# A change to a kernel

A Trainium2 kernel in Tile for eight cores. Each change is traced through the code before it is run; then its result is given, and at the end why.

## The inputs

From the reference program:

~~~python
kernel_name = 'mk_vit_tower_postln_d1_tok_img2048_r4_3fd0f7'
~~~

The reference program's inputs, by name, type and shape, before any split over the cores:

~~~text
x: bfloat16 [16, 256, 64, 2]
L0_tok_log_dt: bfloat16 [256]
L0_tok_log_w_real: bfloat16 [256, 64]
L0_tok_w_imag: bfloat16 [256, 64]
L0_attn_ln_w: bfloat16 [512]
L0_attn_ln_b: bfloat16 [512]
L0_attn_W_in: bfloat16 [512, 1536]
L0_attn_W_out: bfloat16 [512, 512]
L0_ffn_w1: bfloat16 [2048, 512]
L0_ffn_g1: bfloat16 [512]
L0_ffn_w2: bfloat16 [2048, 512]
L0_ffn_g2: bfloat16 [512]
L0_ffn_w3: bfloat16 [512, 2048]
L0_ffn_g3: bfloat16 [2048]
~~~

## The kernel

This version passes the check below. Parts that the changes do not touch are left out, as marked.

~~~python
import math
import numpy as np
import concourse.tile as tile
from concourse import bass, mybir
from concourse.libnrt import PhysicalAddress, get_dma_mask_from_physical, logical_to_physical_core_id
F32 = mybir.dt.float32
BF16 = mybir.dt.bfloat16
F16 = mybir.dt.float16
I16 = mybir.dt.int16
Act = mybir.ActivationFunctionType
Alu = mybir.AluOpType
AX = mybir.AxisListType
GROUPS = [list(range(8))]
ALL = ("core_a", "core_b", "hbm")
MAGIC = float(1.5 * 2**23)
HALF = 1536.0
TWO_PI = 6.283185
def input_shard_spec():
    return {
        "x": (None, ALL, None, None),
        "L0_tok_log_dt": (ALL,),
        "L0_tok_log_w_real": (ALL, None),
        "L0_tok_w_imag": (ALL, None),
        "L0_ffn_w1": (ALL, None),
        "L0_ffn_w2": (ALL, None),
        "L0_ffn_w3": (None, ALL),
    }
def _rope_tables():
    d = np.arange(128) % 32
    inv = np.where(d < 16, 10000.0 ** (-(2.0 * (d // 2)) / 16.0), 0.0)
    ang = inv[:, None] * np.arange(256)[None, :]
    return np.concatenate([np.cos(ang), np.sin(ang)], 1).astype(np.float32)
def _const_blob(bf):
    eye = np.eye(128, dtype=np.float32)
    rot = np.zeros((128, 128), np.float32)
# ... lines 36 to 47 left out
    return np.concatenate([blob, idh, idh2], 1)
def _block_diag(bf):
    m = np.zeros((98, 32, 128), np.float32)
    for r in range(3):
        for h in range(32):
            m[32 * r + h, h] = np.arange(128)
    m[96:] = 1.0
    return m.astype(bf)
def _small_consts():
    sm = np.zeros((128, 48), np.float32)
    sm[0::2, 0] = 1.0
    sm[1::2, 0] = -1.0
    sm[:, 1] = -0.5
    sm[:, 2] = 0.5
    sm[:, 4:8] = 128.0 * np.arange(4)
    sm[:, 8:12] = np.arange(4)
    sm[:32, 16:48] = np.eye(32)
    return sm
def kernel(tc: tile.TileContext, ins: dict, outs: list) -> None:
# ... lines 67 to 70 left out
    V, S, P, T = nc.vector, nc.scalar, nc.gpsimd, nc.tensor
# ... lines 72 to 79 left out
    with ExitStack() as ctx:
# ... lines 81 to 83 left out
        blob = const.tile([128, 6 * 128 + 512 + 256], BF16, name="blob")
        ident, ident2, nident, rot, swap, ones = (blob[:, i * 128 : (i + 1) * 128] for i in range(6))
# ... lines 86 to 88 left out
        sm = const.tile([128, 48], F32, name="sm")
# ... lines 90 to 96 left out
        ldh = sp.tile([96, 1], BF16, name="ldh")
        prm = sp.tile([96, 2, 64], BF16, name="prm")
        bd = sp.tile([98, 32, 128], BF16, name="bd")
        L = sp.tile([98, 2, 64, 2], BF16, name="L")
        xc = sp.tile([128, 4, 128], BF16, name="xc")
        wraw = wp.tile([128, 3, 1024], BF16, name="wraw")
        wabs = wp.tile([128, 1024], BF16, name="wabs")
        w16 = wp.tile([128, 3, 1024], F16, name="w16")
        wT = wp.tile([128, 3, 1024], BF16, name="wT")
        onesf = wp.tile([128, 128], F32, name="onesf")
# ... lines 107 to 121 left out
        win = wts.tile([128, 4, 1536], BF16, name="win")
        wout = wts.tile([128, 4, 512], BF16, name="wout")
        lnwb = const.tile([128, 2, 4], BF16, name="lnwb")
        lnwbf = const.tile([128, 2, 4], F32, name="lnwbf")
        g12 = const.tile([128, 2, 512], BF16, name="g12")
        g3 = const.tile([128, 2048], BF16, name="g3")
# ... lines 128 to 131 left out
        dth = sp.tile([96, 1], F32, name="dth")
        q4 = sp.tile([96, 4, 64], F32, name="q4")
        S.activation(dth[:], ldh[:], Act.Exp)
        S.activation(q4[:, 2, :], prm[:, 0, :], Act.Exp)
        tn = sp.tile([96, 2, 64], F32, name="tn")
# ... lines 137 to 140 left out
        q4d = sp.tile([32, 4, 64, 2], F32, name="q4d")
        P.tensor_copy(q4[:, 3, :], prm[:, 1, :])
        P.tensor_copy(q4d[:], q4[0:32].unsqueeze(3).to_broadcast([32, 4, 64, 2]))
        hi = sp.tile([96, 2, 64], BF16, name="hi")
        r1 = sp.tile([96, 2, 64], F32, name="r1")
        mid = sp.tile([96, 2, 64], BF16, name="mid")
        r2 = sp.tile([96, 2, 64], F32, name="r2")
# ... lines 148 to 154 left out
        pb = psa.tile([128, 4, 32], F32, name="pb", tag="tr", bufs=2)
        for k in range(4):
            T.transpose(pb[:, k, :], q4d[:, k].rearrange("h n p -> h (n p)"), sm[:32, 16:48])
        b4 = sp.tile([128, 4, 32], F32, name="b4")
        V.tensor_copy(b4[:], pb[:])
        arn, tr_, wrn, wi = (b4[:, k, :] for k in range(4))
        eA = sp.tile([128, 32], F32, name="eA")
        th = sp.tile([128, 32], F32, name="th")
        am = sp.tile([128, 4, 32], F32, name="am")
        pmag = sp.tile([128, 4, 32], F32, name="pmag")
# ... lines 165 to 169 left out
        sh = sp.tile([128, 32], F32, name="sh")
        sth = sp.tile([128, 32], F32, name="sth")
        t128 = sp.tile([128, 2, 32], F32, name="t128")
# ... lines 173 to 175 left out
        ya = sp.tile([128, 2, 4, 32], F32, name="ya")
# ... lines 177 to 179 left out
        pcs = sp.tile([128, 2, 4, 32], F32, name="pcs")
        sn = sp.tile([128, 32, 128], F16, name="sn")
        with tc.issue_after(last_exp.ins):
# ... lines 183 to 187 left out
            for q in range(8):
                pe = psa.tile([128, 512], F32, name="pe", tag="pe", bufs=4)
# ... lines 190 to 193 left out
        t12 = sp.tile([128, 2, 16, 32], F16, name="t12")
        pt = psa.tile([128, 512], BF16, name="pt", tag="tr", bufs=2)
# ... lines 196 to 198 left out
        t1n = sp.tile([128, 512], BF16, name="t1n")
        V.tensor_copy(t1n[:], pt[:])
        P.tensor_copy(flat(t12[:, 0]), t1n[:])
        pt2 = psa.tile([128, 512], F32, name="pt2", tag="tr", bufs=2)
        T.matmul(pt2[:], lhsT=swap, rhs=t1n[:], start=True, stop=True)
        V.tensor_copy(flat(t12[:, 1]), pt2[:])
        G = sp.tile([128, 8, 32], F32, name="G")
        Er, Ei, Gr, Gi, D, tm, tm2, em1 = (G[:, i, :] for i in range(8))
        P.tensor_tensor(D, wrn, wrn, op=Alu.mult)
        P.tensor_tensor(tm2, wi, wi, op=Alu.mult)
        P.tensor_tensor(D, D, tm2, op=Alu.add)
# ... lines 210 to 214 left out
        V.tensor_tensor(Gr, Ei, wi, op=Alu.mult)
        V.tensor_tensor(Er, em1, tm, op=Alu.subtract)
        V.tensor_tensor(Gi, Ei, wrn, op=Alu.mult)
        V.tensor_tensor(tm, Er, wrn, op=Alu.mult)
        V.tensor_tensor(tm2, Er, wi, op=Alu.mult)
        V.tensor_tensor(Gr, Gr, tm, op=Alu.subtract)
        V.tensor_tensor(Gi, Gi, tm2, op=Alu.add)
        V.scalar_tensor_tensor(Gr, Gr, 2.0, D, op0=Alu.mult, op1=Alu.mult)
        V.scalar_tensor_tensor(Gi, Gi, -2.0, D, op0=Alu.mult, op1=Alu.mult)
        P.tensor_tensor(pcs[:], pcs[:], pmag[:].unsqueeze(1).to_broadcast([128, 2, 4, 32]), op=Alu.mult)
        Wc = sp.tile([128, 2, 4, 32], F32, name="Wc")
        tw = sp.tile([128, 2, 4, 32], F32, name="tw")
        Wb = sp.tile([128, 2, 4, 32], F16, name="Wb")
# ... lines 228 to 235 left out
        Z = sp.tile([128, 2, 4, 16, 32], F16, name="Z")
# ... lines 237 to 240 left out
        E = sp.tile([128, 32, 128], F16, name="E")
        mag = sp.tile([128, 32, 128], F16, name="mag")
        send = sp.tile([128, 16, 4, 32], F16, name="send")
        for q in range(8):
            hs = slice(4 * q, 4 * q + 4)
            pm = psa.tile([128, 512], F32, name="pm", tag="pe", bufs=4)
# ... lines 247 to 251 left out
        for q in range(8):
            px = psa.tile([128, 4, 4, 16], F32, name="px", tag="px", bufs=2)
# ... lines 254 to 260 left out
            if q >= 4 and q % 2 == 0:
                with tc.issue_after(last_mag.ins):
                    last_acopy = S.copy(o_, i_)
            else:
                last_send = V.tensor_copy(o_, i_)
        xg = wts.tile([128, 8, 256], F16, name="xg")
        with tc.collective(replica_groups=GROUPS, shared_outs=[xg[:]], sems=1) as cc:
            (recv,) = cc.sems
            inc = cc.remote_dma_broadcast_einops(
# ... lines 270 to 273 left out
        wsum = wp.tile([128, 3], F32, name="wsum")
        wall = wp.tile([128, 8, 3], F32, name="wall")
        with tc.issue_after(last_send.ins):
            V.tensor_reduce(wsum[:, 2:3], wraw[:, 2, :], axis=AX.X, op=Alu.add, apply_absolute_value=True)
        with tc.issue_after(last_acopy.ins):
            for k in range(2):
                S.activation(wabs[:], wraw[:, k, :], Act.Abs, accum_out=wsum[:, k : k + 1])
        with tc.issue_after(last_send.ins):
            V.tensor_copy(lnwbf[:], lnwb[:])
        with tc.collective(replica_groups=GROUPS, shared_outs=[wall[:]], sems=1) as cc:
            (recv,) = cc.sems
            inc = cc.remote_dma_broadcast_einops(wall[:], wsum[:], remote_sem=recv, repeat="R p f -> S p R f")
            cc.wait_inc(recv, inc, acquire=[wall[:]])
        nc.sync.dma_start(out=g12[:, 0, :], in_=ins["L0_ffn_g1"][:].unsqueeze(0).to_broadcast([128, 512]))
        nc.sync.dma_start(out=g12[:, 1, :], in_=ins["L0_ffn_g2"][:].unsqueeze(0).to_broadcast([128, 512]))
        nc.sync.dma_start(out=g3[:], in_=ins["L0_ffn_g3"][:].unsqueeze(0).to_broadcast([128, 2048]))
        xv = xg[:].rearrange("p r (c a h) -> p r c a h", c=2, a=4)
        qz = ctx.enter_context(tc.sbuf_pool(name="qz", bufs=2, reuse_waits="tile"))
        att = ExitStack()
        ap_ = att.enter_context(tc.sbuf_pool(name="att", bufs=1, reuse_waits="tile"))
        aw = att.enter_context(tc.sbuf_pool(name="attw", bufs=2, reuse_waits="tile"))
        psb = ctx.enter_context(tc.psum_pool(name="psB", bufs=1, reuse_waits="tile"))
        def bank(shape, dt, name):
            return psb.tile(shape, dt, name=name, tag="bank", bufs=8)
        qbd = ap_.tile([128, 4, 2, 2, 4, 128], BF16, name="qbd")
        vt = ap_.tile([128, 4, 16, 33], BF16, name="vt")
        P.memset(vt[:, :, :, 32:33], 1.0)
        zero_q = lambda g: P.memset(qbd[:, g].rearrange("p b c h q -> p (b c h q)").bitcast(F32), 0.0)
        zero_q(0)
        xp = ap_.tile([128, 2, 4, 256], F16, name="xp")
        for c in range(2):
            for a in range(4):
                (S.copy if c else V.tensor_copy)(xp[:, c, a, :].rearrange("p (r h) -> p r h", r=8), xv[:, :, c, a, :])
        def x2_into(ps, tt_i, stop):
            c, half = divmod(tt_i, 2)
            for a in range(4):
                T.matmul(ps[:, a * 128 : (a + 1) * 128], lhsT=xp[:, c, a, 128 * half : 128 * half + 128],
                         rhs=idh2, start=(a == 0), stop=stop and a == 3, skip_group_check=True)
        def rstd_of(dst, var, eps, n=1):
            V.tensor_scalar(dst, var, eps, None, op0=Alu.add)
            P.tensor_tensor(dst, dst, mhalf if n == 1 else mhalf.to_broadcast([128, n]), op=Alu.pow)
        xnT = ap_.tile([128, 4, 512], BF16, name="xnT")
        px2s = []
        mv = ap_.tile([128, 4, 4], F32, name="mv")
        for i in range(4):
            px2 = bank([128, 512], F32, "px2")
            x2_into(px2, i, True)
            px2s.append(px2)
            st = aw.tile([128, 6], F32, name="st")
            V.bn_stats(st[:], px2[:])
# ... lines 324 to 328 left out
        wtot = wp.tile([128, 3], F32, name="wtot")
        V.tensor_reduce(wtot[:], wall[:].rearrange("p r k -> p k r"), axis=AX.X, op=Alu.add)
        ps_s = bank([128, 3], F32, "ps_s")
        T.matmul(ps_s[:], lhsT=onesf[:], rhs=wtot[:], start=True, stop=True)
        smean = small_p.tile([128, 3], F32, name="smean")
        V.tensor_scalar(smean[:], ps_s[:], 1.0 / (2048 * 512), None, op0=Alu.mult)
        thr = small_p.tile([128, 2, 3], F32, name="thr")
        V.tensor_scalar(thr[:, 0, :], smean[:], 1e-8, 2.0 * math.atanh(0.5), op0=Alu.add, op1=Alu.mult)
        V.reciprocal(thr[:, 1, :], thr[:, 0, :])
        lnp = small_p.tile([128, 2, 3], F32, name="lnp")
        S.activation(lnp[:, 0, :], smean[:], Act.Ln, bias=1.0, scale=1.0)
        S.activation(lnp[:, 1, :], smean[:], Act.Ln, bias=1.0, scale=-1.0)
        atn = small_p.tile([128, 3], F32, name="atn")
        V.tensor_tensor(atn[:], lnp[:, 0, :], lnp[:, 1, :], op=Alu.subtract)
        wall3 = wts.tile([128, 8, 3, 1024], BF16, name="wall3")
        w1T, w2T = (wall3[:, :, k, :].rearrange("p r (a f) -> p r a f", a=4) for k in range(2))
# ... lines 345 to 347 left out
        for c in range(2):
            ptr = [bank([128, 2, 256], BF16, f"ptr{a}") for a in range(2)]
            for half in range(2):
                i = 2 * c + half
                xn = aw.tile([128, 512], BF16, name="xn")
# ... lines 353 to 356 left out
                for a in range(4):
                    T.transpose(ptr[a // 2][:, a % 2, half * 128 : half * 128 + 128], xn[:, a * 128 : a * 128 + 128], ident)
            for a in range(4):
                if a % 2:
                    S.activation(xnT[:, a, c * 256 : c * 256 + 256], ptr[a // 2][:, a % 2, :], Act.Identity,
                                 bias=lnwbf[:, 1, a : a + 1], scale=lnwbf[:, 0, a : a + 1])
                else:
                    V.tensor_scalar(xnT[:, a, c * 256 : c * 256 + 256], ptr[a // 2][:, a % 2, :], lnwbf[:, 0, a : a + 1],
                                    lnwbf[:, 1, a : a + 1], op0=Alu.mult, op1=Alu.add)
        kk = ap_.tile([128, 4, 512], BF16, name="kk")
        ropeb = [r.unsqueeze(1).to_broadcast([128, 2, 256]) for r in rope]
        two = lambda ap: ap.rearrange("p (b s) -> p b s", b=2)
        def qk_tile(f):
            pq = bank([128, 512], F32, "pq")
            for a in range(4):
                T.matmul(pq[:], lhsT=win[:, a, f * 128 : (f + 1) * 128], rhs=xnT[:, a, :], start=a == 0, stop=a == 3)
            q0 = aw.tile([128, 512], BF16, name="q0")
            S.copy(q0[:], pq[:])
            return lambda: qk_rot(f, q0)
        def qk_rot(f, q0):
            pr = bank([128, 512], F32, "pr")
            T.matmul(pr[:], lhsT=rot, rhs=q0[:], start=True, stop=True)
            q1 = aw.tile([128, 512], BF16, name="q1")
            q2 = aw.tile([128, 512], BF16, name="q2")
            (V if f % 4 < 1 else P).tensor_tensor(two(q2[:]), two(q0[:]), ropeb[0], op=Alu.mult)
            V.tensor_tensor(two(q1[:]), two(pr[:]), ropeb[1], op=Alu.mult)
            if f >= 4:
                V.tensor_tensor(kk[:, f - 4, :], q1[:], q2[:], op=Alu.add)
            else:
                for h in range(4):
                    rs = slice(32 * h, 32 * h + 32)
                    V.tensor_tensor(qbd[rs, f, :, :, h, :].rearrange("p b c q -> p (b c) q"),
                                    q1[rs, :].rearrange("p (t q) -> p t q", t=4),
                                    q2[rs, :].rearrange("p (t q) -> p t q", t=4), op=Alu.add)
        ctxq = ap_.tile([128, 4, 512], BF16, name="ctxq")
        sc = 1.0 / math.sqrt(32.0)
        def ternary(k):
            V.tensor_scalar(w16[:, k, :], wraw[:, k, :], thr[:, 1, k : k + 1], HALF, op0=Alu.mult, op1=Alu.add)
            V.tensor_scalar(w16[:, k, :], w16[:, k, :], HALF - 1.0, HALF + 1.0, op0=Alu.max, op1=Alu.min)
            pw = bank([128, 1024], F16, "pw")
            nj, na = (2, 4) if k < 2 else (4, 2)
            for a in range(na):
                for j in range(nj):
                    T.transpose(pw[:, (a * nj + j) * 128 : (a * nj + j + 1) * 128],
                                w16[:, k, (j * na + a) * 128 : (j * na + a + 1) * 128], idh)
            S.activation(wT[:, k, :], pw[:], Act.Copy, bias=-HALF)
        units = [(b, g, qc) for b in range(2) for qc in range(2) for g in range(4)]
        mxs, pTs = {}, {}
        recs = ap_.tile([128, 16, 4, 1], F32, name="recs")
        keep = lambda name, shape, dt: [[qz.tile(shape, dt, name=f"{name}{w}_{i}", bufs=1) for w in range(2)] for i in range(4)]
        hg_all, xt_all = keep("hg", [128, 512], F32), keep("xt", [128, 4, 128], BF16)
        def stage_max(u):
            b, g, qc = units[u]
            mx = aw.tile([128, 4], BF16, name="mx", bufs=3)
            for hp in range(2):
                ps1 = bank([128, 2, 256], F32, "ps1")
                for j in range(2):
                    T.matmul(ps1[:, j, :], lhsT=qbd[:, g, b, qc, 2 * hp + j, :],
                             rhs=kk[:, g, b * 256 : b * 256 + 256], start=True, stop=True)
                V.tensor_reduce(mx[:, 2 * hp : 2 * hp + 2], ps1[:], axis=AX.X, op=Alu.max)
            mxs[u] = mx
        def stage_exp(u, shifted):
            b, g, qc = units[u]
            pTs[u] = []
            for kc in range(2):
                ps2 = bank([128, 4, 128], F32, "ps2")
                T.matmul(ps2[:].rearrange("p h q -> p (h q)"),
                         lhsT=kk[:, g, b * 256 + kc * 128 : b * 256 + kc * 128 + 128],
                         rhs=qbd[:, g, b, qc, :, :].rearrange("p h q -> p (h q)"), start=True, stop=not shifted,
                         skip_group_check=True)
                for h in range(4 if shifted else 0):
                    T.matmul(ps2[:, h, :], lhsT=mxs[u][:, h : h + 1].to_broadcast([128, 128]), rhs=nident,
                             start=False, stop=True, skip_group_check=True)
                p_ = aw.tile([128, 4, 128], BF16, name="pT", bufs=6)
                S.activation(p_[:], ps2[:], Act.Exp, scale=sc)
                pTs[u].append(p_)
        def stage_ctx(u):
            b, g, qc = units[u]
            pc = bank([128, 4, 33], F32, "pc")
            for h in range(4):
                for kc in range(2):
                    T.matmul(pc[:, h, :], lhsT=pTs[u][kc][:, h, :], rhs=vt[:, 2 * b + kc, 4 * g + h, :],
                             start=kc == 0, stop=kc == 1, skip_group_check=True)
            rec = recs[:, u]
            V.reciprocal(rec, pc[:, :, 32:33])
            V.tensor_tensor(ctxq[:, 2 * b + qc, g * 128 : (g + 1) * 128].rearrange("p (h d) -> p h d", h=4),
                            pc[:, :, 0:32], rec.to_broadcast([128, 4, 32]), op=Alu.mult)
        h1 = wts.tile([128, 4, 512], F32, name="h1")
        mv1 = small_p.tile([128, 4, 4], F32, name="mv1")
        scal = small_p.tile([128, 4, 40], F32, name="scal")
        state = [dict() for _ in range(4)]
        holds = []
        def project(i):
            pt_ = bank([128, 512], BF16, "ptc")
            for g in range(4):
                T.transpose(pt_[:, g * 128 : g * 128 + 128], ctxq[:, i, g * 128 : g * 128 + 128], ident)
            cT = aw.tile([128, 512], BF16, name="cT")
            S.copy(cT[:], pt_[:])
            return lambda: project2(i, cT)
        def project2(i, cT):
            po = bank([128, 512], F32, "po")
            x2_into(po, i, False)
            for g in range(4):
                T.matmul(po[:], lhsT=cT[:, g * 128 : g * 128 + 128], rhs=wout[:, g, :], start=False, stop=g == 3,
                         skip_group_check=True)
            st = aw.tile([128, 6], F32, name="st2")
            V.bn_stats(st[:], po[:])
            V.bn_aggr(mv1[:, i, 0:2], st[:])
            rstd_of(mv1[:, i, 2:3], mv1[:, i, 1:2], 1e-5)
            V.scalar_tensor_tensor(mv1[:, i, 3:4], mv1[:, i, 0:1], -1.0, mv1[:, i, 2:3], op0=Alu.mult, op1=Alu.mult)
            S.activation(h1[:, i, :], po[:], Act.Identity, bias=mv1[:, i, 3:4], scale=mv1[:, i, 2:3])
            col = lambda j, n=1: scal[:, i, j : j + n]
            V.tensor_scalar(col(0), mv1[:, i, 1:2], mv1[:, i, 2:3], mv1[:, i, 2:3], op0=Alu.mult, op1=Alu.mult)
            V.tensor_scalar(col(0), col(0), 1e-8, 1e-8, op0=Alu.add, op1=Alu.mult)
            P.tensor_tensor(col(0), col(0), phalf, op=Alu.pow)
            hgs = []
            for w in range(2):
                hg = hg_all[i][w]
                hold = (P if w else V).tensor_tensor(hg[:], h1[:, i, :], g12[:, w, :], op=Alu.mult)
                V.tensor_reduce(col(2 + w), hg[:], axis=AX.X, op=Alu.max, apply_absolute_value=True)
                hgs.append(hg)
            V.tensor_scalar(col(4, 2), col(2, 2), col(0), 1.0 / 127.0, op0=Alu.max, op1=Alu.mult)
            V.reciprocal(col(8, 2), col(4, 2))
            V.reciprocal(col(1), col(0))
            V.tensor_scalar(col(10, 2), col(4, 2), col(1), 0.5e-4, op0=Alu.mult, op1=Alu.mult)
            V.tensor_tensor(col(10, 2), col(10, 2), atn[:, 0:2], op=Alu.mult)
            V.tensor_tensor(col(22), col(11), col(11), op=Alu.mult)
            V.reciprocal(col(23), col(22))
            V.tensor_scalar(col(23), col(23), 1e-16, None, op0=Alu.mult)
            holds.append(hold)
            return lambda: quant_x2(i, hgs)
        def quant_x2(i, hgs):
            col = lambda j, n=1: scal[:, i, j : j + n]
            xqT = []
            for w in range(2):
                xq = qz.tile([128, 512], F16, name=f"xq{w}", bufs=1)
                V.tensor_scalar(xq[:], hgs[w][:], col(8 + w), HALF, op0=Alu.mult, op1=Alu.add)
                pt = bank([128, 512], F16, "ptq")
                for a in range(4):
                    T.transpose(pt[:, a * 128 : a * 128 + 128], xq[:, a * 128 : a * 128 + 128], idh)
                xt = xt_all[i][w]
                S.activation(xt[:].rearrange("p a t -> p (a t)"), pt[:], Act.Copy, bias=-HALF)
                xqT.append(xt)
            state[i].update(col=col, xqT=xqT)
        hhs, hg3s, hqs = {}, {}, {}
        def up(i, n):
            col, xqT = state[i]["col"], state[i]["xqT"]
            if i not in hhs:
                hhs[i] = fw1.tile([128, 2048], BF16, name="hh")
                hg3s[i] = fw1.tile([128, 2048], BF16, name="hg3")
            hh, hg3 = hhs[i], hg3s[i]
            ns = slice(n * 512, n * 512 + 512)
            pab = []
            for w, wt in enumerate((w1T, w2T)):
                p_ = bank([128, 512], F32, f"pu{w}")
                for a in range(4):
                    T.matmul(p_[:], lhsT=xqT[w][:, a, :], rhs=wt[:, 2 * n : 2 * n + 2, a, :], start=a == 0, stop=a == 3)
                pab.append(p_)
            sl = fw1.tile([128, 512], F32, name="sl", bufs=3)
            S.activation(sl[:], pab[0][:], Act.Silu, scale=col(10))
            V.tensor_tensor(hh[:, ns], sl[:], pab[1][:], op=Alu.mult)
            junk = fw1.tile([128, 512], BF16, name="junk", bufs=1)
            S.activation(junk[:], hh[:, ns], Act.Square, accum_out=col(12 + n))
            (V if n == 3 else P).tensor_tensor(hg3[:, ns], hh[:, ns], g3[:, ns], op=Alu.mult)
            V.tensor_reduce(col(16 + n), hg3[:, ns], axis=AX.X, op=Alu.max, apply_absolute_value=True)
        def v_tile(i):
            pv = bank([128, 512], F32, "pv")
            for a in range(4):
                T.matmul(pv[:], lhsT=xnT[:, a, i * 128 : (i + 1) * 128], rhs=win[:, a, 1024:1536], start=a == 0, stop=a == 3)
            S.copy(vt[:, i, :, 0:32], pv[:].rearrange("p (h d) -> p h d", d=32))
        proj, quant, rots = {}, {}, {}
        step = {
            "V": lambda i, n: v_tile(i),
            "K": lambda i, n: rots.update({i: qk_tile(i)}),
            "R": lambda i, n: rots.pop(i)(),
            "W": lambda i, n: ternary(i),
            "S": lambda i, n: stage_exp(10 * i + n, False),
            "C": lambda i, n: stage_ctx(10 * i + n),
            "P": lambda i, n: proj.update({i: project(i)}),
            "B": lambda i, n: quant.update({i: proj[i]()}),
            "Q": lambda i, n: quant[i](),
            "U": lambda i, n: up(i, n),
        }
        def run(plan):
            for p in plan.split():
                step[p[0]](int(p[1]), int(p[2]))
        run("K40 K00 V00 R40 W00 V10 R00 K50 K10 S00 R50 W10 R10 S04 C00 K60 K20 S01 R60 C04 W20 R20 S05 C01")
        with tc.collective(replica_groups=GROUPS, shared_outs=[wall3[:]], sems=1) as cc:
            d = wall3[:].rearrange("p r k f -> p r (k f)")
            inc = cc.remote_dma_broadcast_einops(d, wT[:].rearrange("p k f -> p (k f)"), remote_sem=cc.sems[0],
                                                 repeat="R p f -> S p R f")
            cc.wait_inc(cc.sems[0], inc, acquire=[wall3[:]])
        wtmp.close()
        fw1 = ctx.enter_context(tc.sbuf_pool(name="fw1", bufs=2, side="right", reuse_waits="tile"))
        run("K70 K30 S02 C05 R70 R30 S06 C02 V20 C06 V30 S03 S07 C03 P00 S08 C07 B00 P10 S09 C08 B10 S10 C09 S11 C10")
        run("S12 C11 P20 Q00 S13 C12 B20 Q10 S14 C13 S15 C14 U00 C15")
        okel = small_p.tile([128, 64], BF16, name="okel")
        oks = small_p.tile([128, 64], BF16, name="oks")
        flag = small_p.tile([128, 2], F32, name="flag")
        flagi = small_p.tile([128, 1], mybir.dt.int32, name="flagi")
        rall = recs[:].rearrange("p u h o -> p (u h o)")
        V.tensor_scalar(oks[:], rall, math.exp(60.0), None, op0=Alu.is_le)
        V.scalar_tensor_tensor(okel[:], rall, math.exp(-60.0), oks[:], op0=Alu.is_ge, op1=Alu.mult)
        pk = bank([128, 64], F32, "pk")
        T.matmul(pk[:], lhsT=ones, rhs=okel[:], start=True, stop=True)
        V.tensor_reduce(flag[:, 0:1], pk[:], axis=AX.X, op=Alu.add)
        V.tensor_scalar(flagi[:], flag[:, 0:1], 8192.0, None, op0=Alu.not_equal)
        run("U01")
        redo = nc.values_load(flagi[0:1, 0:1])
        with tc.If(redo != 0):
            for u in range(2):
                stage_max(u)
                stage_exp(u, True)
                stage_ctx(u)
        run("P30 U02 B30 Q20 U03")
        att.close()
        fw = ctx.enter_context(tc.sbuf_pool(name="ffw", bufs=2, reuse_waits="tile"))
        og = ctx.enter_context(tc.sbuf_pool(name="og", bufs=1))
        oall = og.tile([128, 8, 4, 512], BF16, name="oall")
        outv = out[:, :, :].rearrange("(r c) (k p) d -> p r (c k) d", r=8, k=2)
        def scales(i):
            col, hg3 = state[i]["col"], hg3s[i]
            V.tensor_reduce(col(20), col(12, 4), axis=AX.X, op=Alu.add)
            V.scalar_tensor_tensor(col(24), col(20), 1e-8 / 2048, col(23), op0=Alu.mult, op1=Alu.add)
            P.tensor_tensor(col(24), col(24), phalf, op=Alu.pow)
            V.tensor_reduce(col(21), col(16, 4), axis=AX.X, op=Alu.max)
            V.tensor_scalar(col(25), col(21), col(24), 1.0 / 127.0, op0=Alu.max, op1=Alu.mult)
            V.reciprocal(col(27), col(25))
            hq = fw.tile([128, 2048], F16, name="hq")
            hqs[i] = (hq, fw.tile([128, 16, 128], BF16, name="hqT", bufs=3))
            for u in range(2):
                V.tensor_scalar(hq[:, 1024 * u : 1024 * u + 1024], hg3[:, 1024 * u : 1024 * u + 1024], col(27), HALF,
                                op0=Alu.mult, op1=Alu.add)
            V.reciprocal(col(26), col(24))
            V.tensor_scalar(col(28), col(25), col(26), 0.5e-4, op0=Alu.mult, op1=Alu.mult)
            V.tensor_tensor(col(28), col(28), atn[:, 2:3], op=Alu.mult)
        def turn(i, u):
            hq, hqT = hqs[i]
            pt = bank([128, 1024], F16, "pth")
            for k in range(8):
                T.transpose(pt[:, k * 128 : k * 128 + 128], hq[:, (8 * u + k) * 128 : (8 * u + k + 1) * 128], idh)
            dst = hqT[:, 8 * u : 8 * u + 8, :].rearrange("p k t -> p (k t)")
            if i == 3 and u == 1:
                V.tensor_scalar(dst, pt[:], -HALF, None, op0=Alu.add)
            else:
                S.activation(dst, pt[:], Act.Copy, bias=-HALF)
        pys = {}
        def to_first(cc, i, zo):
            for arm in tc.SwitchCoreId([mybir.EngineType.Pool, mybir.EngineType.SP], n=512):
                rank = arm.logical % 8
                dst = logical_to_physical_core_id(arm.logical - rank, arm.node_id_4, trn_type="TRN2")
                free = get_dma_mask_from_physical(arm.pa.phys, dst)
                engines = [e for e in range(16) if free >> e & 1]
                pa = PhysicalAddress.from_phys(dst)
                cc.remote_dma(oall[:, rank, i, :], zo[:], remote_sem=cc.sems[i], pid=pa.pnc, routing_id=arm.pa.rid,
                              dma_engine_mask=sum(1 << e for e in engines[:8]))
                if rank == 0:
                    cc.wait_inc(cc.sems[i], 64, acquire=[oall[:, :, i, :]])
                    nc.sync.dma_start(out=outv[:, :, i, :], in_=oall[:, :, i, :])
        def down(i, u):
            col, hqT = state[i]["col"], hqs[i][1]
            if u == 0:
                pys[i] = bank([128, 512], F32, "py")
            py = pys[i]
            for k in range(8 * u, 8 * u + 8):
                T.matmul(py[:], lhsT=hqT[:, k, :], rhs=w3T[:, k // 2, k % 2, :], start=k == 0, stop=k == 15)
            if u == 0:
                return
            z = fw.tile([128, 512], F32, name="z")
            V.scalar_tensor_tensor(z[:], py[:], col(28), h1[:, i, :], op0=Alu.mult, op1=Alu.add)
            V.bn_stats(col(29, 6), z[:])
            V.bn_aggr(col(35, 2), col(29, 6))
            rstd_of(col(37), col(36), 1e-5)
            zo = fw.tile([128, 512], BF16, name="zo")
            V.tensor_scalar(zo[:], z[:], col(35), col(37), op0=Alu.subtract, op1=Alu.mult)
            if i < 1:
                inc = cc.remote_dma_broadcast_einops(oall[:, :, i, :], zo[:], remote_sem=cc.sems[i],
                                                     repeat="R p f -> S p R f")
                cc.wait_inc(cc.sems[i], inc, acquire=[oall[:, :, i, :]])
                nc.sync.dma_start(out=outv[:, :, i, :], in_=oall[:, :, i, :])
            else:
                to_first(cc, i, zo)
        plan = "S00 U10 U11 U12 T00 T01 U13 S10 D00 D01 Q30 U20 T10 T11 U21 U22 U23 S20 D10 D11 U30 T20 T21 "
        plan += "U31 U32 U33 S30 D20 D21 T30 T31 D30 D31"
        step = {"U": up, "S": lambda i, u: scales(i), "Q": lambda i, u: quant[i](), "T": turn, "D": down}
        with tc.collective(replica_groups=GROUPS, shared_outs=[oall[:, :, i, :] for i in range(4)], sems=4) as cc:
            for p in plan.split():
                step[p[0]](int(p[1]), int(p[2]))
~~~

## The check

Each version is built for the chip and then run in the instruction-level simulator with its race detector on. The run must end, and the outputs must be finite and agree with the reference within bounds. A version can fail by a data race, a semaphore race, a deadlock, NaN or inf, wrong values, a read of memory that it has not written, or a refusal by the build. The simulator fills memory that was never written with NaN and refuses most reads of bytes that still belong to an earlier tile. Tile gives a tile its slot at its first write; tiles of one tag take their slots in the order in which the code first writes them, while other ready work may be reordered; a deadlock over slots is found when the kernel is built.

## Change 1, to the kernel above

~~~diff
--- before.py
+++ after.py
@@ -293,11 +293,18 @@
         ap_ = att.enter_context(tc.sbuf_pool(name="att", bufs=1, reuse_waits="tile"))
         aw = att.enter_context(tc.sbuf_pool(name="attw", bufs=2, reuse_waits="tile"))
         psb = ctx.enter_context(tc.psum_pool(name="psB", bufs=1, reuse_waits="tile"))
+        spares = []
         def bank(shape, dt, name):
+            if spares:
+                spares.append(spares.pop(0))
+                n = math.prod(shape[1:])
+                dims = " ".join(f"d{i}" for i in range(1, len(shape)))
+                sizes = {f"d{i}": shape[i] for i in range(1, len(shape))}
+                return spares[-1][:].bitcast(dt)[:, 0:n].rearrange(f"p ({dims}) -> p {dims}", **sizes)
             return psb.tile(shape, dt, name=name, tag="bank", bufs=8)
         qbd = ap_.tile([128, 4, 2, 2, 4, 128], BF16, name="qbd")
-        vt = ap_.tile([128, 4, 16, 33], BF16, name="vt")
-        P.memset(vt[:, :, :, 32:33], 1.0)
+        vt = ap_.tile([128, 8, 2, 4, 33], BF16, name="vt")
+        P.memset(vt[:, :, :, :, 32:33], 1.0)
         zero_q = lambda g: P.memset(qbd[:, g].rearrange("p b c h q -> p (b c h q)").bitcast(F32), 0.0)
         zero_q(0)
         xp = ap_.tile([128, 2, 4, 256], F16, name="xp")
@@ -388,7 +395,7 @@
                     V.tensor_tensor(qbd[rs, f, :, :, h, :].rearrange("p b c q -> p (b c) q"),
                                     q1[rs, :].rearrange("p (t q) -> p t q", t=4),
                                     q2[rs, :].rearrange("p (t q) -> p t q", t=4), op=Alu.add)
-        ctxq = ap_.tile([128, 4, 512], BF16, name="ctxq")
+        ctxq = ap_.tile([128, 8, 2, 128], BF16, name="ctxq")
         sc = 1.0 / math.sqrt(32.0)
         def ternary(k):
             V.tensor_scalar(w16[:, k, :], wraw[:, k, :], thr[:, 1, k : k + 1], HALF, op0=Alu.mult, op1=Alu.add)
@@ -401,80 +408,99 @@
                                 w16[:, k, (j * na + a) * 128 : (j * na + a + 1) * 128], idh)
             S.activation(wT[:, k, :], pw[:], Act.Copy, bias=-HALF)
         units = [(b, g, qc) for b in range(2) for qc in range(2) for g in range(4)]
-        mxs, pTs = {}, {}
+        pTs = {}
         recs = ap_.tile([128, 16, 4, 1], F32, name="recs")
         keep = lambda name, shape, dt: [[qz.tile(shape, dt, name=f"{name}{w}_{i}", bufs=1) for w in range(2)] for i in range(4)]
         hg_all, xt_all = keep("hg", [128, 512], F32), keep("xt", [128, 4, 128], BF16)
-        def stage_max(u):
-            b, g, qc = units[u]
-            mx = aw.tile([128, 4], BF16, name="mx", bufs=3)
-            for hp in range(2):
-                ps1 = bank([128, 2, 256], F32, "ps1")
-                for j in range(2):
-                    T.matmul(ps1[:, j, :], lhsT=qbd[:, g, b, qc, 2 * hp + j, :],
-                             rhs=kk[:, g, b * 256 : b * 256 + 256], start=True, stop=True)
-                V.tensor_reduce(mx[:, 2 * hp : 2 * hp + 2], ps1[:], axis=AX.X, op=Alu.max)
-            mxs[u] = mx
-        def stage_exp(u, shifted):
+        def stage_exp(u):
             b, g, qc = units[u]
             pTs[u] = []
             for kc in range(2):
                 ps2 = bank([128, 4, 128], F32, "ps2")
                 T.matmul(ps2[:].rearrange("p h q -> p (h q)"),
                          lhsT=kk[:, g, b * 256 + kc * 128 : b * 256 + kc * 128 + 128],
-                         rhs=qbd[:, g, b, qc, :, :].rearrange("p h q -> p (h q)"), start=True, stop=not shifted,
-                         skip_group_check=True)
-                for h in range(4 if shifted else 0):
-                    T.matmul(ps2[:, h, :], lhsT=mxs[u][:, h : h + 1].to_broadcast([128, 128]), rhs=nident,
-                             start=False, stop=True, skip_group_check=True)
+                         rhs=qbd[:, g, b, qc, :, :].rearrange("p h q -> p (h q)"), start=True, stop=True)
                 p_ = aw.tile([128, 4, 128], BF16, name="pT", bufs=6)
                 S.activation(p_[:], ps2[:], Act.Exp, scale=sc)
                 pTs[u].append(p_)
+        def shifted(j):
+            kj = kk[:].rearrange("p g (b k) -> p (g b) k", b=2)[:, bass.ds(j, 1), :].rearrange("p o k -> p (o k)")
+            qj = qbd[:].rearrange("p g b c h q -> p (g b) (c h q)")[:, bass.ds(j, 1), :].rearrange("p o f -> p (o f)")
+            vj = vt[:, bass.ds(j, 1)].rearrange("p o k h d -> p (o k) h d")
+            cj = ctxq[:, bass.ds(j, 1)].rearrange("p o c f -> p (o c) f")
+            for qc in range(2):
+                mx = aw.tile([128, 4], BF16, name="mx")
+                for hp in range(2):
+                    ps1 = bank([128, 2, 256], F32, "ps1")
+                    for h in (2 * hp, 2 * hp + 1):
+                        T.matmul(ps1[:, h % 2, :], lhsT=qj[:, qc * 512 + h * 128 : qc * 512 + h * 128 + 128], rhs=kj,
+                                 start=True, stop=True)
+                    V.tensor_reduce(mx[:, 2 * hp : 2 * hp + 2], ps1[:], axis=AX.X, op=Alu.max)
+                pT = []
+                for kc in range(2):
+                    ps2 = bank([128, 4, 128], F32, "ps2")
+                    T.matmul(ps2[:].rearrange("p h q -> p (h q)"), lhsT=kj[:, kc * 128 : kc * 128 + 128],
+                             rhs=qj[:, qc * 512 : qc * 512 + 512], start=True, stop=False, skip_group_check=True)
+                    for h in range(4):
+                        T.matmul(ps2[:, h, :], lhsT=mx[:, h : h + 1].to_broadcast([128, 128]), rhs=nident,
+                                 start=False, stop=True, skip_group_check=True)
+                    p_ = aw.tile([128, 4, 128], BF16, name="pT", bufs=6)
+                    S.activation(p_[:], ps2[:], Act.Exp, scale=sc)
+                    pT.append(p_)
+                rec = aw.tile([128, 4, 1], F32, name="rec")
+                context(pT, vj, cj[:, qc, :], rec[:])
         def stage_ctx(u):
             b, g, qc = units[u]
+            context(pTs[u], vt[:, 2 * g + b], ctxq[:, 2 * g + b, qc, :], recs[:, u])
+        def context(pT, v, dst, rec):
             pc = bank([128, 4, 33], F32, "pc")
             for h in range(4):
                 for kc in range(2):
-                    T.matmul(pc[:, h, :], lhsT=pTs[u][kc][:, h, :], rhs=vt[:, 2 * b + kc, 4 * g + h, :],
+                    T.matmul(pc[:, h, :], lhsT=pT[kc][:, h, :], rhs=v[:, kc, h, :],
                              start=kc == 0, stop=kc == 1, skip_group_check=True)
-            rec = recs[:, u]
             V.reciprocal(rec, pc[:, :, 32:33])
-            V.tensor_tensor(ctxq[:, 2 * b + qc, g * 128 : (g + 1) * 128].rearrange("p (h d) -> p h d", h=4),
-                            pc[:, :, 0:32], rec.to_broadcast([128, 4, 32]), op=Alu.mult)
+            V.tensor_tensor(dst.rearrange("p (h d) -> p h d", h=4), pc[:, :, 0:32], rec.to_broadcast([128, 4, 32]),
+                            op=Alu.mult)
         h1 = wts.tile([128, 4, 512], F32, name="h1")
         mv1 = small_p.tile([128, 4, 4], F32, name="mv1")
         scal = small_p.tile([128, 4, 40], F32, name="scal")
         state = [dict() for _ in range(4)]
         holds = []
+        cTs, pos = {}, {}
         def project(i):
             pt_ = bank([128, 512], BF16, "ptc")
             for g in range(4):
-                T.transpose(pt_[:, g * 128 : g * 128 + 128], ctxq[:, i, g * 128 : g * 128 + 128], ident)
+                T.transpose(pt_[:, g * 128 : g * 128 + 128], ctxq[:, 2 * g + i // 2, i % 2, :], ident)
             cT = aw.tile([128, 512], BF16, name="cT")
             S.copy(cT[:], pt_[:])
-            return lambda: project2(i, cT)
-        def project2(i, cT):
+            cTs[i] = cT
+        col_of = lambda i: lambda j, n=1: scal[:, i, j : j + n]
+        def residual(i):
             po = bank([128, 512], F32, "po")
             x2_into(po, i, False)
             for g in range(4):
-                T.matmul(po[:], lhsT=cT[:, g * 128 : g * 128 + 128], rhs=wout[:, g, :], start=False, stop=g == 3,
+                T.matmul(po[:], lhsT=cTs[i][:, g * 128 : g * 128 + 128], rhs=wout[:, g, :], start=False, stop=g == 3,
                          skip_group_check=True)
+            pos[i] = po
             st = aw.tile([128, 6], F32, name="st2")
             V.bn_stats(st[:], po[:])
             V.bn_aggr(mv1[:, i, 0:2], st[:])
             rstd_of(mv1[:, i, 2:3], mv1[:, i, 1:2], 1e-5)
+        def norm(i):
             V.scalar_tensor_tensor(mv1[:, i, 3:4], mv1[:, i, 0:1], -1.0, mv1[:, i, 2:3], op0=Alu.mult, op1=Alu.mult)
-            S.activation(h1[:, i, :], po[:], Act.Identity, bias=mv1[:, i, 3:4], scale=mv1[:, i, 2:3])
-            col = lambda j, n=1: scal[:, i, j : j + n]
+            S.activation(h1[:, i, :], pos[i][:], Act.Identity, bias=mv1[:, i, 3:4], scale=mv1[:, i, 2:3])
+            col = col_of(i)
             V.tensor_scalar(col(0), mv1[:, i, 1:2], mv1[:, i, 2:3], mv1[:, i, 2:3], op0=Alu.mult, op1=Alu.mult)
             V.tensor_scalar(col(0), col(0), 1e-8, 1e-8, op0=Alu.add, op1=Alu.mult)
             P.tensor_tensor(col(0), col(0), phalf, op=Alu.pow)
-            hgs = []
+        def gains(i):
             for w in range(2):
-                hg = hg_all[i][w]
-                hold = (P if w else V).tensor_tensor(hg[:], h1[:, i, :], g12[:, w, :], op=Alu.mult)
-                V.tensor_reduce(col(2 + w), hg[:], axis=AX.X, op=Alu.max, apply_absolute_value=True)
-                hgs.append(hg)
+                hold = (P if w else V).tensor_tensor(hg_all[i][w][:], h1[:, i, :], g12[:, w, :], op=Alu.mult)
+            holds.append(hold)
+        def steps(i):
+            col = col_of(i)
+            for w in range(2):
+                V.tensor_reduce(col(2 + w), hg_all[i][w][:], axis=AX.X, op=Alu.max, apply_absolute_value=True)
             V.tensor_scalar(col(4, 2), col(2, 2), col(0), 1.0 / 127.0, op0=Alu.max, op1=Alu.mult)
             V.reciprocal(col(8, 2), col(4, 2))
             V.reciprocal(col(1), col(0))
@@ -483,14 +509,12 @@
             V.tensor_tensor(col(22), col(11), col(11), op=Alu.mult)
             V.reciprocal(col(23), col(22))
             V.tensor_scalar(col(23), col(23), 1e-16, None, op0=Alu.mult)
-            holds.append(hold)
-            return lambda: quant_x2(i, hgs)
-        def quant_x2(i, hgs):
-            col = lambda j, n=1: scal[:, i, j : j + n]
+        def quant_x2(i):
+            col = col_of(i)
             xqT = []
             for w in range(2):
                 xq = qz.tile([128, 512], F16, name=f"xq{w}", bufs=1)
-                V.tensor_scalar(xq[:], hgs[w][:], col(8 + w), HALF, op0=Alu.mult, op1=Alu.add)
+                V.tensor_scalar(xq[:], hg_all[i][w][:], col(8 + w), HALF, op0=Alu.mult, op1=Alu.add)
                 pt = bank([128, 512], F16, "ptq")
                 for a in range(4):
                     T.transpose(pt[:, a * 128 : a * 128 + 128], xq[:, a * 128 : a * 128 + 128], idh)
@@ -500,18 +524,23 @@
             state[i].update(col=col, xqT=xqT)
         hhs, hg3s, hqs = {}, {}, {}
         def up(i, n):
-            col, xqT = state[i]["col"], state[i]["xqT"]
-            if i not in hhs:
+            up_mm(i, n)
+            up_post(i, n)
+        pabs = {}
+        def up_mm(i, n):
+            xqT = state[i]["xqT"]
+            pab = pabs.setdefault((i, n), [])
+            for w, wt in enumerate((w1T, w2T)):
+                if len(pab) < 2:
+                    pab.append(bank([128, 512], F32, f"pu{w}"))
+                for a in range(4):
+                    T.matmul(pab[w][:], lhsT=xqT[w][:, a, :], rhs=wt[:, 2 * n : 2 * n + 2, a, :], start=a == 0, stop=a == 3)
+        def up_post(i, n):
+            if n == 0:
                 hhs[i] = fw1.tile([128, 2048], BF16, name="hh")
                 hg3s[i] = fw1.tile([128, 2048], BF16, name="hg3")
-            hh, hg3 = hhs[i], hg3s[i]
+            col, hh, hg3, pab = state[i]["col"], hhs[i], hg3s[i], pabs[i, n]
             ns = slice(n * 512, n * 512 + 512)
-            pab = []
-            for w, wt in enumerate((w1T, w2T)):
-                p_ = bank([128, 512], F32, f"pu{w}")
-                for a in range(4):
-                    T.matmul(p_[:], lhsT=xqT[w][:, a, :], rhs=wt[:, 2 * n : 2 * n + 2, a, :], start=a == 0, stop=a == 3)
-                pab.append(p_)
             sl = fw1.tile([128, 512], F32, name="sl", bufs=3)
             S.activation(sl[:], pab[0][:], Act.Silu, scale=col(10))
             V.tensor_tensor(hh[:, ns], sl[:], pab[1][:], op=Alu.mult)
@@ -523,19 +552,24 @@
             pv = bank([128, 512], F32, "pv")
             for a in range(4):
                 T.matmul(pv[:], lhsT=xnT[:, a, i * 128 : (i + 1) * 128], rhs=win[:, a, 1024:1536], start=a == 0, stop=a == 3)
-            S.copy(vt[:, i, :, 0:32], pv[:].rearrange("p (h d) -> p h d", d=32))
-        proj, quant, rots = {}, {}, {}
+            S.copy(vt[:, i // 2 :: 2, i % 2, :, 0:32], pv[:].rearrange("p (g h d) -> p g h d", g=4, d=32))
+        rots = {}
         step = {
             "V": lambda i, n: v_tile(i),
             "K": lambda i, n: rots.update({i: qk_tile(i)}),
             "R": lambda i, n: rots.pop(i)(),
             "W": lambda i, n: ternary(i),
-            "S": lambda i, n: stage_exp(10 * i + n, False),
+            "S": lambda i, n: stage_exp(10 * i + n),
             "C": lambda i, n: stage_ctx(10 * i + n),
-            "P": lambda i, n: proj.update({i: project(i)}),
-            "B": lambda i, n: quant.update({i: proj[i]()}),
-            "Q": lambda i, n: quant[i](),
-            "U": lambda i, n: up(i, n),
+            "P": lambda i, n: project(i),
+            "B": lambda i, n: residual(i),
+            "H": lambda i, n: norm(i),
+            "G": lambda i, n: gains(i),
+            "X": lambda i, n: steps(i),
+            "Q": lambda i, n: quant_x2(i),
+            "M": up_mm,
+            "A": up_post,
+            "U": up,
         }
         def run(plan):
             for p in plan.split():
@@ -548,8 +582,8 @@
             cc.wait_inc(cc.sems[0], inc, acquire=[wall3[:]])
         wtmp.close()
         fw1 = ctx.enter_context(tc.sbuf_pool(name="fw1", bufs=2, side="right", reuse_waits="tile"))
-        run("K70 K30 S02 C05 R70 R30 S06 C02 V20 C06 V30 S03 S07 C03 P00 S08 C07 B00 P10 S09 C08 B10 S10 C09 S11 C10")
-        run("S12 C11 P20 Q00 S13 C12 B20 Q10 S14 C13 S15 C14 U00 C15")
+        run("K70 K30 S02 C05 R70 R30 S06 C02 V20 C06 V30 S03 S07 C03 S08 C07 P00 S09 C08 B00 P10 S10 C09 H00")
+        run("S11 C10 B10 G00 S12 C11 H10 X00 S13 C12 P20 G10 Q00 S14 C13 B20 X10 S15 C14 H20 Q10 C15 M00")
         okel = small_p.tile([128, 64], BF16, name="okel")
         oks = small_p.tile([128, 64], BF16, name="oks")
         flag = small_p.tile([128, 2], F32, name="flag")
@@ -561,14 +595,15 @@
         T.matmul(pk[:], lhsT=ones, rhs=okel[:], start=True, stop=True)
         V.tensor_reduce(flag[:, 0:1], pk[:], axis=AX.X, op=Alu.add)
         V.tensor_scalar(flagi[:], flag[:, 0:1], 8192.0, None, op0=Alu.not_equal)
-        run("U01")
+        run("M01")
         redo = nc.values_load(flagi[0:1, 0:1])
         with tc.If(redo != 0):
-            for u in range(2):
-                stage_max(u)
-                stage_exp(u, True)
-                stage_ctx(u)
-        run("P30 U02 B30 Q20 U03")
+            spares.extend([bank([128, 512], F32, f"spare{i}") for i in range(4)])
+            with tc.For_i(0, 8) as j:
+                shifted(j)
+            run("P00 B00 H00 G00 X00 Q00 P10 B10 H10 G10 X10 Q10 P20 B20 H20 M00 M01")
+            spares.clear()
+        run("A00 G20 A01 P30 U02 X20 B30 U03 H30 Q20 G30 X30")
         att.close()
         fw = ctx.enter_context(tc.sbuf_pool(name="ffw", bufs=2, reuse_waits="tile"))
         og = ctx.enter_context(tc.sbuf_pool(name="og", bufs=1))
@@ -614,7 +649,7 @@
                     cc.wait_inc(cc.sems[i], 64, acquire=[oall[:, :, i, :]])
                     nc.sync.dma_start(out=outv[:, :, i, :], in_=oall[:, :, i, :])
         def down(i, u):
-            col, hqT = state[i]["col"], hqs[i][1]
+            col, hqT = col_of(i), hqs[i][1]
             if u == 0:
                 pys[i] = bank([128, 512], F32, "py")
             py = pys[i]
@@ -638,7 +673,7 @@
                 to_first(cc, i, zo)
         plan = "S00 U10 U11 U12 T00 T01 U13 S10 D00 D01 Q30 U20 T10 T11 U21 U22 U23 S20 D10 D11 U30 T20 T21 "
         plan += "U31 U32 U33 S30 D20 D21 T30 T31 D30 D31"
-        step = {"U": up, "S": lambda i, u: scales(i), "Q": lambda i, u: quant[i](), "T": turn, "D": down}
+        step = {"U": up, "S": lambda i, u: scales(i), "Q": lambda i, u: quant_x2(i), "T": turn, "D": down}
         with tc.collective(replica_groups=GROUPS, shared_outs=[oall[:, :, i, :] for i in range(4)], sems=4) as cc:
             for p in plan.split():
                 step[p[0]](int(p[1]), int(p[2]))
~~~

### Trace

1. The diff, in order:
   - `bank` gains a `spares` mode that returns views of ready PSUM tiles.
   - `vt` becomes `[128,8,2,4,33]`, with its memset reshaped. `ctxq` becomes `[128,8,2,128]`.
   - `stage_max` goes. `stage_exp` loses its shifted branch. `shifted(j)` arrives with dynamic slices of `kk`, `qbd`, `vt` and `ctxq`. `context` is shared.
   - `project2` splits into `residual`, `norm`, `gains` and `steps`. `quant_x2` takes only `i`.
   - `up` splits into `up_mm` and `up_post`, with `pabs`.
   - `v_tile` writes a strided `vt` slice. The step table and plans change.
   - The `If` body holds four spares, a `For_i` of 8, and a rerun of tiles 0 to 2.
   - `down` and the last table use `col_of` and `quant_x2`.

2. Does the new `vt` layout agree between writer and reader? `v_tile(i)` writes `vt[:, i // 2 :: 2, i % 2, :, 0:32]`.
   - For i=0 the indices are 0,2,4,6 with kc 0. For i=3 they are 1,3,5,7 with kc 1.
   - The source is `(g h d)` with g=4, h=4, d=32, which is 512 columns.
   - `stage_ctx` reads `vt[:, 2 * g + b]`, then `v[:, kc, h, :]`. Old tile `2b+kc`, head `4g+h` maps to index 2g+b, kc, h, so the two agree.
   - Column 32 comes from the memset over 8·2·4 = 64 places, as before (4·16). Size is 2112 elements both ways.
   - The copy has three free dims, `[528,4] [33,4] [1,32]`. The memset strides 264, 132, 33 also fit three dims beside a unit one.

3. `ctxq`: `context` writes `ctxq[:, 2g+b, qc, :]`, and `project(i)` reads `ctxq[:, 2 * g + i // 2, i % 2, :]`.
   - With i = 2b+qc these match. Size is 2048 elements as before.
   - `P00` needs units 0 to 3, and C03 comes before it. `P10` needs 4 to 7, and C07 precedes. `P20` needs 8 to 11, and C11 precedes. `P30` needs 12 to 15, and C15 precedes.

4. Is any stage read before its producer in the new plans?
   - Tile 0 runs P00, B00, H00, G00, X00, Q00, M00. Tile 1 runs P10, B10, H10, X10 with G10 ahead of X10, then Q10.
   - Tile 2 has P20, B20, H20 before the branch and G20, X20, Q20 after it. Tile 3 runs P30, B30, H30, G30, X30, then `Q30` in the last plan before `U30`.
   - `state[0]` is set by Q00 before `up_mm` reads `state[i]["xqT"]`.
   - `hhs[i]` is made when n == 0. A00 precedes A01, U02 and U03, and U10, U20, U30 open their tiles. `col(10)` for tile 0 is written in X00, before A00. This order holds.

5. `pT` has `bufs=6`, two per unit. Around `S07 C03 S08 C07`, units 3 and 7 occupy four slots. C03 releases two before S08. Later at most two units are pending, so six slots suffice.

6. Could the longer hold of `po` lock up the eight banks? Between B10 and H10 come S12 (2) and C11 (1). Between B20 and H20 come S15 (2) and C14 (1). Between B00 and H00 come ptc (1), S10 (2) and C09 (1). Each of those is drained by an instruction written before the H step, so no ring forms.

7. The tightest count is at the branch.
   - M00 leaves two banks unread until A00, and M01 two until A01, so four are held.
   - `pk` is finished by the `V.tensor_reduce` into `flag`. `pos[2]` is finished by H20. The pc of C15 is finished by its multiply.
   - Four spares then make 4 + 4 = 8, equal to `bufs=8`. The spares' writes need no reader that comes later than themselves.
   - The inner reruns M00 and M01 find `len(pab)` equal to 2 and take no new bank. After the block, P30 may take a spare's bank, since `spares.clear()` ends their use.

8. Does `spares.extend([bank(...) ...])` recurse into the spare mode? The list is built before `extend` runs, so `spares` is empty for all four calls and real tiles come back. Each is `[128,512]` F32, one 2 KiB bank.
   - Views: `[128,2,256]` F32 has n=512. `[128,4,33]` has n=132. `[128,512]` BF16 or F16 takes 512 of 1024 half-words.
   - For one free dim the pattern is `p (d1) -> p d1`. All are within bounds. Each result is an AP, and later users only slice it or call `rearrange`.

9. Can rotation hand out a bank still in use? One `qc` takes five: ps1 s0, ps1 s1, ps2 s2, ps2 s3, pc s0.
   - The max over s0 is read before pc reuses it, and the reduce precedes in code, so Tile's tracking orders that write after the read. The second `qc` begins at s1.
   - Ten calls per body repeat statically, and the back edge is a full barrier by default.
   - In the rerun, `P00` takes one bank and `B00` the next, and H00 reads `pos[0]` before Q00 takes two more.

10. Written bits in the reused banks: the Trainium skill, in PSUM — Partial Sum Buffer, says a starting matmul clears the bits of the whole bank in the quadrants written.
    - `ps2` starts across 512 columns, then adds `nident` products with `start=False`, which is right.
    - `ps1` has two starts on disjoint halves with nothing added later, so cleared bits lose no data.
    - `x2_into` starts at a=0. Columns for a=1 to 3 find clear bits and overwrite, then the wout products add.
    - `pc` finishes each head's pair before the next starts. Stale bits from earlier matmuls are cleared likewise.

11. Dynamic slices: `kk` becomes (g b) of 256 columns, `qbd` (g b) of 1024, and j=0, 3, 7 gives g,b = 0,0; 1,1; 3,1. `vt` and `ctxq` use the same 2g+b.
    - The `(o k)` merges have o of count 1 and contiguous rows: 1·256 for `kk`, 1·1024 for `qbd`.
    - The partition dim stays first. The last trip ends at 8·256 = 2048 and 8·1024 = 8192, the full sizes.
    - Only TensorE and VectorE use j-based addresses, both over SBUF.

12. Are values outside the block stale after a redo? Context is recomputed for all 16 units, tiles 0 and 1 through Q, tile 2 through H, and M00 and M01 again. G20 and P30 come after. `hg_all`, `h1`, `scal` and `xt_all` are overwritten in place, so nothing old survives.
    - The M reruns start again with `a == 0`, replacing the old sums.
    - No cross-core send lies inside the branch, so cores may diverge.

13. Spares are requested outside the loop, first written inside it, and used after it. s0 to s3 are all written in the first `qc`, and their last use is in the rerun, so the live range covers the whole loop. Other new tags are small: `rec` is 16 bytes and `mx` drops to two slots.

14. Partly left out: `_const_blob`. Only `ident`, `nident` and `idh` come from it and their use is unchanged.

15. Weighing: no ordering, count or index failed. The riskiest new access is the set of four spares beside four held `pu` banks. It is closed by `if len(pab) < 2`, which keeps the total at exactly eight. Some doubt stays over a tile whose first write falls in the nested loop. The forecast is a pass.

Verdict before the run: it passes the check (chance of passing: 77 in 100).

### Result

The version passed the check.

## Why change 1 passed

A near version deadlocked:

~~~text
concourse.bass_interp.DeadlockException: Deadlock detected!
Tile ps1_1236 (needed by I-1223, BassTileLoopBlock from kernel.py::594) is waiting for a slot of tag 'bank' of pool 'psB' (bufs=8); only 4 of that tag's slots are held (by pu0_1185, pu0_1205, pu1_1190, pu1_1210), but this control-flow block can't start until as many are free as its body uses.
If the tiles on a line above must be live at the same time, raise bufs= for their tag or give some of them another tag.
Core 0 deadlocked waiting for tile slot ps1_1236 (space=PSUM, bytes=262144, tag=Some("bank_psB_424")) in instruction I-1223
[cut]
~~~

From that version to this one:

~~~diff
--- before.py
+++ after.py
@@ -294,5 +294,12 @@
         aw = att.enter_context(tc.sbuf_pool(name="attw", bufs=2, reuse_waits="tile"))
         psb = ctx.enter_context(tc.psum_pool(name="psB", bufs=1, reuse_waits="tile"))
+        spares = []
         def bank(shape, dt, name):
+            if spares:
+                spares.append(spares.pop(0))
+                n = math.prod(shape[1:])
+                dims = " ".join(f"d{i}" for i in range(1, len(shape)))
+                sizes = {f"d{i}": shape[i] for i in range(1, len(shape))}
+                return spares[-1][:].bitcast(dt)[:, 0:n].rearrange(f"p ({dims}) -> p {dims}", **sizes)
             return psb.tile(shape, dt, name=name, tag="bank", bufs=8)
         qbd = ap_.tile([128, 4, 2, 2, 4, 128], BF16, name="qbd")
@@ -592,7 +599,9 @@
         redo = nc.values_load(flagi[0:1, 0:1])
         with tc.If(redo != 0):
+            spares.extend([bank([128, 512], F32, f"spare{i}") for i in range(4)])
             with tc.For_i(0, 8) as j:
                 shifted(j)
             run("P00 B00 H00 G00 X00 Q00 P10 B10 H10 G10 X10 Q10 P20 B20 H20 M00 M01")
+            spares.clear()
         run("A00 G20 A01 P30 U02 X20 B30 U03 H30 Q20 G30 X30")
         att.close()
~~~

The risky place is the bank budget at the branch. `M00` and `M01` each open two `pu` tiles, which `A00` and `A01` read only after the join, so four of the eight `bank` slots stay held across `tc.If`.

The near version took fresh tiles inside `shifted`: per trip four `ps1`, four `ps2` and two `pc`, ten in all. Its message states the deciding rule: the loop block cannot start until as many slots are free as its body uses. It names exactly `pu0` and `pu1` twice as the holders, with `ps1_1236` waiting. Four slots were free and the body's need was larger; the message does not print that need. The holders are released only by code after the block, so the wait never ends.

The passing version runs `spares.extend([bank([128, 512], F32, f"spare{i}") for i in range(4)])` before the loop. Inside, `bank` rotates views of those four tiles, so the body asks for no further tile of the tag, and 4 + 4 = 8. Reuse stays sound because each reader precedes the next writer of the same spare: `V.tensor_reduce` on the first `ps1` comes before `pc` takes that bank. In the rerun, `if len(pab) < 2` keeps the `pu` tiles as they are, and `spares.clear()` restores ordinary tiles for `P30`.

On a chip. No chip run of this version is shown, and a pass in the simulator leaves that open.

The trace in hindsight. The forecast was right. Steps 7 to 9 decided it: four held, four spares, views instead of new tiles, safe rotation. Recounted: five calls per `qc`, ten per trip, and 4 + 4 = 8.

Step 14 is false as written: `rot`, `swap`, `ones` and `idh2` come from the same blob too, and the rerun reads `idh2` through `x2_into`; their use is unchanged, so nothing follows from it. Step 15 credits the wrong line: while `spares` is filled, `bank` returns views, so the total stays at eight even without `if len(pab) < 2`. That guard skips needless `bank` calls in the rerun, and the near version had it as well; the rotation in `bank` is what closed the loop's need. The trace never stated the rule in the near version's message, that the loop block cannot start until as many slots are free as its body uses.

The pass settles step 15's doubt over a tile first written inside the nested loop, the case that step 13 describes. No step's conclusion leaned on the left-out lines.

To carry over. When a `tc.For_i` inside a `tc.If` draws tiles from a tag of which some slots are held until after the join by tiles that the loop does not use, check that the slots left free cover every tile of that tag that the loop's body uses and that holds no slot yet, since the loop block waits for them all before it starts.
